# A change to a kernel

A Trainium2 kernel in raw Bass. Each change is traced through the code before it is run; then its result is given, and at the end why.

## The inputs

From the reference program:

~~~python
kernel_name = 'mk_adaln_d2_jaxref_r8_d8c63c'
~~~

The reference program's inputs, by name, type and shape:

~~~text
L0_attn_x: float32 [16, 256, 128]
L0_attn_Wattn: float32 [128, 384]
L0_attn_battn: float32 [384]
L0_attn_Wproj: float32 [128, 128]
L0_attn_bproj: float32 [128]
L0_attn_embk: float32 [128, 8]
L0_attn_embv: float32 [128, 8]
L0_ffn_gate_w: float32 [128, 8]
L0_ffn_c_fc: float32 [8, 128, 512]
L0_ffn_fc_bias: float32 [8, 1, 512]
L0_ffn_c_proj: float32 [8, 512, 128]
L0_ffn_proj_bias: float32 [8, 1, 128]
L0_c: float32 [16, 128]
L0_wmod: float32 [128, 768]
L1_attn_wq: float32 [128, 128]
L1_attn_bq: float32 [128]
L1_attn_wk: float32 [128, 128]
L1_attn_bk: float32 [128]
L1_attn_wv: float32 [128, 128]
L1_attn_bv: float32 [128]
L1_attn_wo: float32 [128, 128]
L1_attn_bo: float32 [128]
L1_attn_wi1: float32 [64, 128]
L1_attn_bi1: float32 [64]
L1_attn_wi2: float32 [1, 64]
L1_attn_bi2: float32 [1]
L1_ffn_Wr: float32 [128, 8]
L1_ffn_br: float32 [8]
L1_ffn_Wi: float32 [8, 128, 512]
L1_ffn_bi: float32 [8, 512]
L1_ffn_Wg: float32 [8, 128, 512]
L1_ffn_bg: float32 [8, 512]
L1_ffn_Wo: float32 [8, 512, 128]
L1_ffn_bo: float32 [8, 128]
L1_ffn_gamma: float32 [8, 128]
L1_ffn_beta: float32 [8, 128]
L1_c: float32 [16, 128]
L1_wmod: float32 [128, 768]
~~~

## The kernel

This version passes the check below. Parts that the changes do not touch are left out, as marked.

~~~python
from contextlib import ExitStack
import concourse.bass as bass
from concourse import mybir
ALU = mybir.AluOpType
ACT = mybir.ActivationFunctionType
AX = mybir.AxisListType
F32 = mybir.dt.float32
I32 = mybir.dt.int32
U32 = mybir.dt.uint32
P = 128
B, T, C, H = 16, 256, 128, 16
HD = C // H
NTOK = B * T
NT = NTOK // P
CH = 512
# ... lines 16 to 23 left out
HALVES = 2 * B
E = 8
def view(ap, offset, dims):
    return bass.AP(ap.tensor, ap.offset + offset, [list(ap.ap[0])] + dims)
def wait(eng, sem, value):
    if isinstance(value, int) and value <= 0:
        return
    eng.wait_ge(sem, value)
def phase_semaphore(nc, k, name):
    sem = nc.alloc_semaphore(name)
# ... lines 34 to 42 left out
        self.eng, self.sem, self.n = eng, sem, 0
# ... lines 44 to 49 left out
        def sb(n, s, dt=F32):
            return ctx.enter_context(nc.sbuf_tensor(n, s, dt))
        def sem(n):
            return phase_semaphore(nc, k, n)
# ... lines 54 to 137 left out
        def sb(n, s, dt=F32):
            return ctx.enter_context(nc.sbuf_tensor(n + name, s, dt))
        def sem(n):
            return phase_semaphore(nc, k, n + name)
        stats = sb("stats", [P, NT, 6])
        moments = sb("moments", [P, NT, 2])
        std, rstd, shift = sb("std", [P, NT]), sb("rstd", [P, NT]), sb("shift", [P, NT])
# ... lines 145 to 151 left out
        turned, stats_ready, var_ready, std_ready = sem("turned"), sem("stats_ready"), sem("var_ready"), sem("std_ready")
# ... lines 153 to 253 left out
GROUPS = H // 4
QUADRANT = 4 * HD
# ... lines 256 to 316 left out
def spread(sp, a, b):
    for z in range(2):
        for t in range(TB):
            at = 64 * z + HD * t
            sp.dma_start(a.q_spread[at:at + HD, b % 2, :, :],
                         bass.AP(a.q_dram.tensor, 64 * z * NTOK + b * T, [[NTOK, HD], [HD * NTOK, 8], [1, T]])
                         ).then_inc(a.spread_in[b % 2], 16)
# ... lines 324 to 332 left out
def rel_project_phase(nc, k, a):
    with ExitStack() as ctx:
        def sem(n):
            return phase_semaphore(nc, k, n)
# ... lines 337 to 339 left out
        q_ready, k_ready, v_ready = sem("q_ready0"), sem("k_ready0"), sem("v_ready0")
# ... lines 341 to 377 left out
        def _(act):
            act.wait_ge(w_in, 48)
            for n in range(NCH):
                act.wait_ge(q_ready, n + 1)
                act.activation(a.qT[:, n * CH:(n + 1) * CH], ps[:, n % 2, :], ACT.Identity,
                               bias=bqk[:, 0:1]).then_inc(q_copied, 1)
# ... lines 384 to 405 left out
def rel_attention_phase(nc, k, a):
    with ExitStack() as ctx:
        def sb(n, s, dt=F32):
            return ctx.enter_context(nc.sbuf_tensor(n, s, dt))
        def sem(n):
            return phase_semaphore(nc, k, n)
        v_diag = sb("v_diag0", [P, 2, 2, H, QUADRANT])
        prob = sb("prob", [P, 2, GROUPS, 2 * T])
        neg_max = sb("neg_max", [P, 2, GROUPS, 2])
        probT = sb("probT", [P, 3, GROUPS, 4, P])
        rel_y = sb("rel_y", [P, 2, 2 * NB, H, 4])
        rden, y_T, upd = sb("rden0", [P, T]), sb("y_T0", [P, 2, T]), sb("upd0", [P, 2, T])
        ps_s = ctx.enter_context(nc.psum_tensor("ps_s", [P, GROUPS, CH], F32))
        ps_t = ctx.enter_context(nc.psum_tensor("ps_t", [P, 2, CH], F32))
        ps_r = ctx.enter_context(nc.psum_tensor("ps_r", [P, CH], F32))
        ps_y = ctx.enter_context(nc.psum_tensor("ps_y", [P, 2, T], F32))
        v_ready, high_clear, low_clear = sem("v_ready"), sem("high_clear"), sem("low_clear")
        score, future_out, maxed, subbed, expd = sem("score"), sem("future_out"), sem("maxed"), sem("subbed"), sem("expd")
        turned, copied, rel_done, rel_masked = sem("turned"), sem("copied"), sem("rel_done"), sem("rel_masked")
        y_done, rden_ready, y_ready, projd, gated, added = (sem(n) for n in ("y_done", "rden_ready", "y_ready", "projd", "gated", "added"))
        block = ctx.enter_context(nc.Block())
        PAIRS = NP * B
        def exists(m):
            return 0 <= m < PAIRS
# ... lines 430 to 453 left out
        def _(pool):
            def values(b):
                wait(pool, y_done, b - 1)
                for ch in range(2):
                    m = pool.tensor_copy(view(v_diag[:, b % 2, ch, 0, :], 0, [[16 * HD, 4], [5 * HD, 4], [1, HD]]),
                                         view(a.v[:, (2 * b + ch) * C:(2 * b + ch + 1) * C], 0, [[QUADRANT, 4], [HD, 4], [1, HD]]))
                m.then_inc(v_ready, 1)
            def add(b):
                pool.wait_ge(gated, b + 1)
                xs = k.xT[:, b * T:(b + 1) * T]
                pool.tensor_tensor(xs, xs, upd[:, b % 2, :], ALU.add).then_inc(added, 1)
# ... lines 465 to 476 left out
        def _(pe):
            def scores(m):
# ... lines 479 to 488 left out
                for s in range(2):
                    for hp in range(2):
                        for i in range(4):
                            for z in range(2):
                                tile = 4 * (2 * j + s) + i
                                at = T + TB * z - TB * tile
                                x = pe.matmul(ps_s[rows(i), 2 * z + hp, s * n:(s + 1) * n],
                                              a.q_rel[64 * z:64 * (z + 1), b % 2, tile, hp, :],
                                              a.e_rel[64 * z:64 * (z + 1), at:at + n], start=False, stop=True,
                                              skip_group_check=True)
                x.then_inc(score, 1)
            def turn(m):
                n = keys(m)
                pe.wait_ge(expd, m + 1)
                t = turns(m)
                for s in range(2):
                    for ch, ks in chunks(m):
                        wait(pe, copied, t - 1)
                        for p in range(GROUPS):
                            at = s * n + ch * P
                            x = pe.transpose(ps_t[0:ks, t % 2, p * P:(p + 1) * P], prob[:, m % 2, p, at:at + ks], k.ident[:, :])
                        x.then_inc(turned, 1)
                        t += 1
# ... lines 512 to 525 left out
            def values(b, half, heads):
# ... lines 527 to 549 left out
            def project(b):
                pe.wait_ge(y_ready, b + 1)
                pe.matmul(ps_y[:, 0, :], a.wproj[:, :], y_T[:, b % 2, :], start=True, stop=True).then_inc(projd, 1)
# ... lines 553 to 572 left out
        def _(dve):
            def shift(m):
# ... lines 575 to 577 left out
                dve.tensor_tensor(edge, edge, view(a.future[:, :, :], 0, [[0, GROUPS], [PAIR, 2], [1, PAIR]]),
                                  ALU.add).then_inc(future_out, 1)
                dve.wait_ge(future_out, m + 1)
                dve.tensor_reduce(neg_max[:, m % 2, :, :], split(ps_s[:, 0, :], m), AX.X, ALU.max, negate=True).then_inc(maxed, 1)
                dve.wait_ge(maxed, m + 1)
                wait(dve, turned, turns(m - 1) if m >= 2 else 0)
                dve.tensor_tensor(split(prob[:, m % 2, 0, :], m), split(ps_s[:, 0, :], m),
                                  view(neg_max[:, m % 2, :, :], 0, [[2, GROUPS], [1, 2], [0, n]]), ALU.add).then_inc(subbed, 1)
            def mask(m):
                b, j = place(m)
                dve.wait_ge(rel_done, m + 1)
                dve.tensor_tensor(rel_y[:, b % 2, 4 * j:4 * j + 4, :, :], ps_r[:, 0:T].rearrange("p (w h t) -> p w h t", w=4, h=H),
                                  view(a.head_mask[:, :], 0, [[0, 4], [0, H], [1, 4]]), ALU.mult).then_inc(rel_masked, 1)
            def normalize(b):
                dve.wait_ge(y_done, b + 1)
                dve.reciprocal(rden[:, :], ps_y[:, 1, :]).then_inc(rden_ready, 1)
                dve.wait_ge(rden_ready, b + 1)
                dve.tensor_tensor(y_T[:, b % 2, :], ps_y[:, 0, :], rden[:, :], ALU.mult).then_inc(y_ready, 1)
            dve.memset(probT[:, 0, :, :, :], 0.0)
            dve.memset(probT[:, 2, :, :, :], 0.0).then_inc(low_clear, 1)
            for m in range(PAIRS + 4):
                b, j = place(m)
                if exists(m):
                    shift(m)
                if exists(m - 2):
                    mask(m - 2)
                if b >= 1 and j == 2:
                    normalize(b - 1)
        @block.scalar
        def _(act):
            def exp(m):
                act.wait_ge(subbed, m + 1)
                p_ = split(prob[:, m % 2, 0, :], m)
                act.activation(p_, p_, ACT.Exp).then_inc(expd, 1)
            def copy(m):
                j = m % NP
                t = turns(m)
                for s in range(2):
                    for ch, ks in chunks(m):
                        act.wait_ge(turned, t + 1)
                        act.activation(probT[0:ks, store(m, ch), :, (2 * j + s) % 4, :],
                                       ps_t[0:ks, t % 2, :].rearrange("p (g c) -> p g c", g=GROUPS), ACT.Copy).then_inc(copied, 1)
                        t += 1
            def gate(b):
                act.wait_ge(projd, b + 1)
                wait(act, added, b - 1)
                act.activation(upd[:, b % 2, :], ps_y[:, 0, :], ACT.Identity, scale=k.mod[:, 0, 2, b:b + 1],
                               bias=a.gate_bias[:, b:b + 1]).then_inc(gated, 1)
            act.wait_ge(low_clear, 1)
            for m in range(PAIRS + 4):
                b, j = place(m)
                if exists(m - 1):
                    copy(m - 1)
                if j == 3 and b >= 1:
                    gate(b - 1)
# ... lines 633 to 639 stand in the diff
    w_rows, wi1_rows, bq, bi1, bi2, wi2, bkv = a.w_rows, a.wi1_rows, a.bq, a.bi1, a.bi2, a.wi2, a.bkv
    def column(name, n):
        return d[name].rearrange("(p o) -> p o", o=1)[0:n, :]
    def beside(block):
        @block.sync
        def _(sp):
            for i, name in enumerate(("wq", "wk", "wv", "wo")):
                sp.dma_start(w_rows[:, i, :], d["L1_attn_" + name]).then_inc(w_in, 16)
            sp.dma_start(wi1_rows[:, :], d["L1_attn_wi1"]).then_inc(w_in, 16)
            sp.dma_start(bq[:, :], column("L1_attn_bq", P), allow_slow_non_contiguous=True).then_inc(w_in, 16)
            sp.dma_start(a.bo[:, :], column("L1_attn_bo", P), allow_slow_non_contiguous=True).then_inc(w_in, 16)
            sp.dma_start(bi1[:, :], column("L1_attn_bi1", C // 2), allow_slow_non_contiguous=True).then_inc(w_in, 16)
            sp.dma_start(wi2[:, :], d["L1_attn_wi2"].rearrange("o p -> p o"), allow_slow_non_contiguous=True).then_inc(w_in, 16)
            sp.dma_start(bi2[:, :], bass.AP(d["L1_attn_bi2"].tensor, 0, [[0, P], [1, 1]]),
                         allow_slow_non_contiguous=True).then_inc(w_in, 16)
            for i, name in enumerate(("bk", "bv")):
                sp.dma_start(bkv[:, i * C:(i + 1) * C],
                             bass.AP(d["L1_attn_" + name].tensor, 0, [[0, P], [1, C]])).then_inc(w_in, 16)
        @block.gpsimd
        def _(pool):
            step = Chain(pool, pool_step)
# ... lines 661 to 678 stand in the diff
def sparse_project_phase(nc, k, a):
    with ExitStack() as ctx:
        def sb(n, s, dt=F32):
            return ctx.enter_context(nc.sbuf_tensor(n, s, dt))
        def sem(n):
            return phase_semaphore(nc, k, n)
        w_in, const_ready, before = a.w_in, a.const_ready, a.before
        w_rows, wi1_rows, bq, bi1, bi2, wi2, bkv = a.w_rows, a.wi1_rows, a.bq, a.bi1, a.bi2, a.wi2, a.bkv
        w_T = sb("w_T1", [P, 3 * C])
        wi1_T = sb("wi1_T", [P, C // 2])
        wi2_rep = sb("wi2_rep", [C // 2, P])
        hid = sb("hid1", [C // 2, 2, CH])
        imp_row = sb("imp_row", [P, NTOK])
        imp_col = sb("imp_col", [P, NT])
        compared = sb("compared", [P, 4, 2, T])
        above = sb("above", [P, NT])
        tied = sb("tied", [P, NT])
        ps = ctx.enter_context(nc.psum_tensor("ps_proj1", [P, 8, CH], F32))
        w_turned, w_copied, wi2_ready = sem("w_turned1"), sem("w_copied1"), sem("wi2_ready")
        q_ready, kv_ready, hid_ready, imp_ready = sem("q_ready1"), sem("kv_ready1"), sem("hid_ready1"), sem("imp_ready1")
        q_copied, kv_copied, hid_copied, imp_copied = sem("q_copied1"), sem("kv_copied1"), sem("hid_copied1"), sem("imp_copied1")
        turned, col_ready, ranked = sem("imp_turned"), sem("col_ready"), sem("ranked")
        block = ctx.enter_context(nc.Block())
        @block.tensor
        def _(pe):
            pe.wait_ge(w_in, 16 * 12)
            for i in range(4):
                pe.transpose(ps[:, 0, i * C:(i + 1) * C], w_rows[:, i, :], k.ident[:, :])
            pe.transpose(ps[:, 1, 0:C // 2], wi1_rows[:, :], k.ident[0:C // 2, 0:C // 2]).then_inc(w_turned, 1)
            pe.wait_ge(w_copied, 3)
            pe.wait_ge(wi2_ready, 1)
            for n in range(NCH + 2):
                if n < NCH:
                    h = k.hT[:, n * CH:(n + 1) * CH]
# ... lines 713 to 715 left out
                    pe.matmul(ps[:, n % 2, :], w_T[:, 0:C], h, start=True, stop=True).then_inc(q_ready, 1)
# ... lines 717 to 730 left out
                if n >= 2:
# ... lines 732 to 737 left out
                    m.then_inc(turned, 1)
        @block.scalar
        def _(act):
            act.wait_ge(w_turned, 1)
            act.activation(w_T[:, :], ps[:, 0, 0:3 * C], ACT.Copy).then_inc(w_copied, 1)
            act.activation(a.wo_T[:, :], ps[:, 0, 3 * C:4 * C], ACT.Copy).then_inc(w_copied, 1)
            act.activation(wi1_T[:, :], ps[:, 1, 0:C // 2], ACT.Copy).then_inc(w_copied, 1)
            for n in range(NCH + 1):
                if n < NCH:
                    act.wait_ge(hid_ready, n + 1)
                    wait(act, imp_ready, n - 1)
                    act.activation(hid[:, n % 2, :], ps[0:C // 2, 4, :], ACT.Relu, bias=bi1[:, 0:1]).then_inc(hid_copied, 1)
                if n >= 1:
                    act.wait_ge(imp_ready, n)
                    act.activation(imp_row[:, (n - 1) * CH:n * CH], ps[:, 5, :], ACT.Identity, bias=bi2[:, 0:1]).then_inc(imp_copied, 1)
        @block.vector
        def _(dve):
            dve.wait_ge(w_in, 16 * 12)
            dve.tensor_scalar(wi2_rep[:, :], k.ones[0:C // 2, :], wi2[:, 0:1], None, ALU.mult).then_inc(wi2_ready, 1)
            dve.tensor_scalar(a.gate_bias[:, :], k.mod[:, 1, 2, :], a.bo[:, 0:1], None, ALU.mult)
            for n in range(NCH + 2):
                if n < NCH:
                    dve.wait_ge(q_ready, n + 1)
                    dve.tensor_scalar(a.qT[:, n * CH:(n + 1) * CH], ps[:, n % 2, :], bq[:, 0:1], QK_SCALE,
                                      ALU.add, ALU.mult).then_inc(q_copied, 1)
                    for g in range(2):
                        u = 2 * n + g
                        dve.wait_ge(kv_ready, u + 1)
                        dve.tensor_tensor(a.kv[:, 2 * u:2 * u + 2, :], ps[:, 2 + u % 2, :].rearrange("p (j c) -> p j c", j=2),
                                          view(bkv[:, :], 0, [[0, 2], [1, 2 * C]]), ALU.add).then_inc(kv_copied, 1)
                if n >= 2:
                    c = n - 2
                    dve.wait_ge(turned, c + 1)
# ... lines 771 to 775 left out
                    dve.nop(nofuse=True)
                    for j in range(4):
                        t = 4 * c + j
                        row = imp_row[:, t // 2 * T:(t // 2 + 1) * T]
                        dve.tensor_scalar(compared[:, j, 0, :], row, imp_col[:, t:t + 1], 0.0, ALU.is_gt, ALU.add,
                                          accum_out=above[:, t:t + 1])
                        m = dve.scalar_tensor_tensor(out=compared[:, j, 1, :], in0=row, scalar=imp_col[:, t:t + 1],
                                                     in1=before[:, t % 2, :], op0=ALU.is_equal, op1=ALU.mult,
                                                     accum_out=tied[:, t:t + 1])
                    m.then_inc(ranked, 1)
            dve.wait_ge(ranked, NCH)
            dve.tensor_tensor(a.rank[:, :], above[:, :], tied[:, :], ALU.add)
def sparse_attention_phase(nc, k, a):
    with ExitStack() as ctx:
        def sb(n, s, dt=F32):
            return ctx.enter_context(nc.sbuf_tensor(n, s, dt))
# ... lines 792 to 1047 stand in the diff
            return ctx.enter_context(nc.sbuf_tensor(n, s, dt))
        a = Place()
# ... lines 1050 to 1056 stand in the diff
            k.hT = tb("hT1", [P, NTOK])
            a.w_rows = tb("w_rows1", [P, 4, C])
            a.wi1_rows, a.wi2, a.bi2 = tb("wi1_rows", [C // 2, C]), tb("wi2", [C // 2, 1]), tb("bi2", [P, 1])
            a.bq, a.bi1, a.bkv = tb("bq1", [P, 1]), tb("bi1", [C // 2, 1]), tb("bkv1", [P, 2 * C])
            a.before = tb("before", [P, 2, T])
            norm_phase(nc, k, "_n10", 1, 0, sparse_tables(nc, d, k, a))
            sparse_project_phase(nc, k, a)
        sparse_attention_phase(nc, k, a)
TOPK = 2
FF = 4 * C
FK = FF // P
# ... lines 1068 to 1072 left out
KT = TOPK * NT
def route_tables(nc, k, r, name, gate_w, gate_b, weights):
# ... lines 1075 to 1078 left out
    def beside(block):
        @block.sync
        def _(sp):
            sp.dma_start(r.w[:, :], gate_w).then_inc(r.w_in, 16)
            if gate_b is not None:
                sp.dma_start(r.bias[:, :], bass.AP(gate_b.tensor, 0, [[0, P], [1, E]])).then_inc(r.w_in, 16)
            for f, (_, b) in enumerate(weights.fc):
                sp.dma_start(r.fc_biases[:, :, f, :], b.rearrange("e (p f) -> p e f", p=P)).then_inc(r.tables_in, 16)
            for i, t in enumerate(weights.rows):
                sp.dma_start(r.out_rows[:, i, :, :], bass.AP(t.tensor, 0, [[0, P], [1, E * C]])).then_inc(r.tables_in, 16)
# ... lines 1089 to 1093 left out
        def _(pool):
            step = Chain(pool, pool_step)
            def count(out, pattern, base=0, channel_multiplier=0):
                step(pool.iota(out, pattern, base=base, channel_multiplier=channel_multiplier,
                               allow_small_or_imprecise_dtypes=True))
            step(pool.memset(r.earlier[:, :], 1.0))
            step(pool.affine_select(out=r.earlier[:, :], in_=r.earlier[:, :], compare_op=ALU.is_gt, fill=0.0, base=0,
                                    pattern=[[1, P]], channel_multiplier=-1))
            count(r.prio[:, :], [[-1, E]], base=E)
            count(r.steps[:, :, :], [[0, E], [XS, MAXT]])
            count(r.lane[:, :], [[1, P]])
            count(r.column[:, :], [[1, SC]])
            count(r.choice_id[:, :], [[P, KT]], base=1, channel_multiplier=1)
            count(r.slot_id[:, :], [[P, SC]], base=TOPK * NTOK + 1, channel_multiplier=1)
            count(r.tile_no[:, :, :], [[1, XTILES], [0, E]])
            pool.sem_inc(r.const_ready, 1)
    return beside
def route_phase(nc, k, r, name, biased, capacity):
    with ExitStack() as ctx:
        def sb(n, s, dt=F32):
            return ctx.enter_context(nc.sbuf_tensor(n + name, s, dt))
        def sem(n):
            return phase_semaphore(nc, k, n + name)
# ... lines 1117 to 1119 left out
        top = sb("top", [P, TOPK, NT])
        best = sb("best", [P, NT])
        gap = sb("gap", [P, NT])
        total = sb("total", [P, KT, E])
        upto = sb("upto", [P, KT, E])
        rank = sb("rank_e", [P, KT, E])
# ... lines 1126 to 1131 left out
        slot = sb("slot_f", [P, KT])
# ... lines 1133 to 1140 left out
        bias, prio, earlier, steps, tile_no = r.bias, r.prio, r.earlier, r.steps, r.tile_no
# ... lines 1142 to 1252 left out
def expert_phase(nc, k, r, name, weights, gated):
# ... lines 1254 to 1256 left out
    with ExitStack() as ctx:
        def sb(n, s, dt=F32):
            return ctx.enter_context(nc.sbuf_tensor(n + name, s, dt))
        def sem(n):
            return phase_semaphore(nc, k, n + name)
# ... lines 1262 to 1273 left out
        ps_o = ctx.enter_context(nc.psum_tensor("ps_o" + name, [P, 2, CH], F32))
        if gated:
# ... lines 1276 to 1280 left out
            exponent_ready, var_ready, inv_ready = sem("exponent_ready"), sem("var_ready"), sem("inv_ready")
# ... lines 1282 to 1287 left out
        g_ready, out_ready, out_read, y_ready = sem("g_ready"), sem("out_ready"), sem("out_read"), sem("y_ready")
# ... lines 1289 to 1291 left out
        def exists(j):
            return not isinstance(j, int) or 0 <= j < XTILES
        def tiles(eng, step, first=0, last=XTILES):
# ... lines 1295 to 1309 left out
            def step(i, s):
                j = UNROLL * i + s
                wait(sp, out_ready, j - UNROLL + 1)
                e = sp.value_load(r.expert[0:1, bass.ds(j, 1)], min_val=0, max_val=E - 1)
                for f, (w, _) in enumerate(weights.fc):
                    sp.dma_start(fc[:, s, f, :], w[bass.ds(e, 1), :, :].rearrange("o p f -> (o p) f")).then_inc(w_in[s], 16)
                sp.dma_start(proj[:, s, :, :], weights.proj[bass.ds(e, 1), :, :].rearrange("o (p f) c -> (o p) f c", p=P)).then_inc(w_in[s], 16)
                sp.dma_start(fc_bias[:, s, :], fc_biases[:, bass.ds(e, 1), :, :]).then_inc(w_in[s], 16)
            tiles(sp, step)
        @block.tensor
        def _(pe):
            def first_layer(i, s):
                n = UNROLL * i + s + 1
                slot, count = ring(i, s, 1)
# ... lines 1324 to 1332 left out
            def turn(i, s):
                n = UNROLL * i + s + 2
                slot, count = ring(i, s, 2)
                pe.wait_ge(x_in[slot], 32 * count)
                wait(pe, x_copied, n)
                for h in range(2):
                    m = pe.transpose(ps_x[:, h * P:(h + 1) * P], x_rows[:, slot, h, :], k.ident[:, :])
                m.then_inc(x_turned, 1)
# ... lines 1341 to 1348 left out
            def step(i, s):
                j = UNROLL * i + s
                if exists(j + 1):
                    first_layer(i, s)
                if exists(j + 2):
                    turn(i, s)
                if exists(j):
                    second_layer(j, s)
            tiles(pe, step, first=-2)
        @block.scalar
        def _(act):
            def step(i, s):
                n = UNROLL * i + s + 1
                if exists(n):
                    slot, _ = ring(i, s, 1)
                    for g in range(2):
                        for l in range(nf):
# ... lines 1366 to 1368 left out
                            for f in (2 * g, 2 * g + 1):
                                m = act.activation(out[:, slot % 2, f, :], ps_h[:, l, g, f % 2, :],
                                                   ACT.Tanh if l else ACT.Gelu, scale=0.5 if l else 1.0,
                                                   bias=fc_bias[:, slot, l * FK + f:l * FK + f + 1])
# ... lines 1373 to 1385 left out
            def gate(n, slot, g):
                dve.wait_ge(act_ready, 4 * n + 2 * g + 2)
                a1 = act1[:, slot, 2 * g:2 * g + 2, :]
                dve.scalar_tensor_tensor(out=a1, in0=act2[:, slot, 2 * g:2 * g + 2, :], scalar=1.0, in1=a1,
                                         op0=ALU.add, op1=ALU.mult).then_inc(g_ready, 1)
# ... lines 1391 to 1428 left out
            def normalize(i, s, gamma, beta):
                j = UNROLL * i + s
                dve.wait_ge(inv_ready, j + 1)
                y_free(i, s)
                for h in range(2):
                    m = dve.scalar_tensor_tensor(out=y[:, s, h, :], in0=cen[:, s % 2, h, :], scalar=moments[:, s % 2, h, 0:1],
                                                 in1=gamma, op0=ALU.subtract, op1=ALU.mult)
                m.then_inc(scaled, 1)
                dve.wait_ge(scaled, j + 1)
                for h in range(2):
                    m = dve.scalar_tensor_tensor(out=y[:, s, h, :], in0=y[:, s, h, :], scalar=inv_std[:, s % 2, h:h + 1],
                                                 in1=beta, op0=ALU.mult, op1=ALU.add)
                m.then_inc(y_ready, 1)
# ... lines 1442 to 1466 left out
            def gather(j, slot):
                pool.wait_ge(token_ready, 1 if isinstance(j, int) and j < UNROLL else j - UNROLL + 2)
                pool.nop(nofuse=True)
                for h in range(2):
                    pool.indirect_dma_start(out=x_rows[:, slot, h, :], out_offset=None, in_=k.h_dram,
                                            in_offset=bass.IndirectOffsetOnAxis(ap=token_now[:, slot, h:h + 1], axis=0)).then_inc(x_in[slot], 16)
# ... lines 1473 to 1496 left out
def combine_phase(nc, k, r, name, layer):
    with ExitStack() as ctx:
        def sb(n, s, dt=F32):
            return ctx.enter_context(nc.sbuf_tensor(n + name, s, dt))
        def sem(n):
            return phase_semaphore(nc, k, n + name)
        got = sb("got", [P, TOPK, NT, C])
        part = sb("part", [P, 2, 4, C])
        both = sb("both", [P, 2, 4, C])
        ps = ctx.enter_context(nc.psum_tensor("ps_comb" + name, [P, 2, CH], F32))
        rows_in = [sem(f"rows_in{n}_") for n in range(NCH)]
        part_ready, both_ready, turned, added = sem("part_ready"), sem("both_ready"), sem("turned"), sem("added")
# ... lines 1509 to 1553 left out
        def sb(n, s, dt=F32):
            return ctx.enter_context(nc.sbuf_tensor(n + name, s, dt))
# ... lines 1556 to 1591 left out
        turned, copied_dve, copied_act, stored = (phase_semaphore(nc, k, n) for n in ("out_turned", "copied_dve", "copied_act", "out_stored"))
# ... lines 1593 to 1620 left out
        def sb(n, s, dt=F32):
            return ctx.enter_context(nc.sbuf_tensor(n, s, dt))
        k = Place()
        k.semaphores = []
        k.ident, k.ones, k.eps = sb("ident", [P, P]), sb("ones", [P, P]), sb("eps", [P, 1])
        k.mod = sb("mod", [P, 2, 6, B])
        k.xT = sb("xT", [P, NTOK])
# ... lines 1628 to 1638 left out
        def sb(n, s, dt=F32):
            return ctx.enter_context(nc.sbuf_tensor(n, s, dt))
# ... lines 1641 to 1646 left out
        a.qT, a.kT, a.v = sb("qT0", [P, NTOK]), sb("kT0", [P, NTOK]), sb("v0", [P, NT * C])
        a.ev, a.e_rel = sb("ev", [P, T * HD]), sb("e_rel", [P, 3 * P])
        a.wproj, a.bproj, a.gate_bias = sb("wproj0", [P, C]), sb("bproj0", [P, 1]), sb("gate_bias0", [P, B])
        a.head_mask, a.t_mask = sb("head_mask", [P, 4]), sb("t_mask", [P, TB])
# ... lines 1651 to 1688 left out
~~~

## The check

Each version is built for the chip and then run in the instruction-level simulator with its race detector on. The run must end, and the outputs must be finite and agree with the reference within bounds. A version can fail by a data race, a semaphore race, a deadlock, NaN or inf, wrong values, a read of memory that it has not written, or a refusal by the build. The simulator fills memory that was never written with NaN and refuses most reads of bytes that still belong to an earlier tile.

## Change 1, to the kernel above

~~~diff
--- before.py
+++ after.py
@@ -633,7 +633,6 @@
                 if exists(m):
                     exp(m)
 KEPT = max(1, int(T * 0.3))
-PARTS = ((0, 6), (6, 6), (12, 4))
 def sparse_tables(nc, d, k, a):
     a.w_in, a.const_ready, pool_step = (phase_semaphore(nc, k, n) for n in ("w_in1", "const_ready3", "pool_step3"))
     w_in, const_ready, before = a.w_in, a.const_ready, a.before
@@ -661,18 +660,13 @@
             step(pool.memset(before[:, :, :], 1.0))
             step(pool.affine_select(out=before[:, :, :], in_=before[:, :, :], compare_op=ALU.is_gt, fill=0.0, base=0,
                                     pattern=[[P, 2], [-1, T]], channel_multiplier=1))
-            m = a.group_mask[:, :, :]
-            step(pool.memset(m, 1.0))
-            step(pool.affine_select(out=m, in_=m, compare_op=ALU.is_ge, fill=0.0, base=0,
-                                    pattern=[[-HD, 4], [1, 4 * HD]], channel_multiplier=0))
-            step(pool.affine_select(out=m, in_=m, compare_op=ALU.is_ge, fill=0.0, base=HD - 1,
-                                    pattern=[[HD, 4], [-1, 4 * HD]], channel_multiplier=0))
-            m = a.head_mask[:, :]
-            step(pool.memset(m, 1.0))
-            step(pool.affine_select(out=m, in_=m, compare_op=ALU.is_ge, fill=0.0, base=0,
-                                    pattern=[[-HD, H]], channel_multiplier=1))
-            step(pool.affine_select(out=m, in_=m, compare_op=ALU.is_ge, fill=0.0, base=HD - 1,
-                                    pattern=[[HD, H]], channel_multiplier=-1))
+            step(pool.memset(a.head_mask[:, :], 1.0))
+            for p in range(4):
+                m = a.head_mask[4 * HD * p:4 * HD * (p + 1), :]
+                step(pool.affine_select(out=m, in_=m, compare_op=ALU.is_ge, fill=0.0, base=0,
+                                        pattern=[[-HD, 4]], channel_multiplier=1))
+                step(pool.affine_select(out=m, in_=m, compare_op=ALU.is_ge, fill=0.0, base=HD - 1,
+                                        pattern=[[HD, 4]], channel_multiplier=-1))
             pool.iota(a.places[:, :], [[1, KEPT]], base=0, channel_multiplier=0,
                       allow_small_or_imprecise_dtypes=True).then_inc(const_ready, 1)
     return beside
@@ -792,256 +786,195 @@
         def sem(n):
             return phase_semaphore(nc, k, n)
         select = sb("select", [P, 2, 2, KEPT])
-        kv_kept = sb("kv_kept", [KEPT, 2, 2 * C])
-        k_diag = sb("k_diag", [P, 2, H * KEPT])
-        v_diag = sb("v_diag", [KEPT, 2, H, 4 * HD])
-        q_now = sb("q_now", [P, 2, T])
-        prob = sb("prob1", [P, 4, H, KEPT])
-        top = sb("top1", [P, 4, H])
-        den = sb("den1", [P, 4, H])
-        rden = sb("rden1", [P, 4, H])
-        probT = sb("probT1", [KEPT, 2, CH])
-        y_T = sb("y_T1", [P, 2, P])
-        upd = sb("upd1", [P, 2, P])
-        ps_s = ctx.enter_context(nc.psum_tensor("ps_s1", [P, 3, CH], F32))
+        k_diag = sb("k_diag", [P, 2, 4, KEPT])
+        v_diag = sb("v_diag", [KEPT, 3, H, 4 * HD])
+        prob = sb("prob1", [P, 2, 4, 4, KEPT])
+        neg_max = sb("neg_max1", [P, 2, 4, 4])
+        probT = sb("probT1", [KEPT, 2, 4, 4, T])
+        row_sum, row_inv = sb("row_sum1", [P, 2, 2, H]), sb("row_inv1", [P, 2, 2, H])
+        inv_wide, inv_y = sb("inv_wide1", [P, 2, 2, H, HD]), sb("inv_y1", [P, T])
+        y_T, upd = sb("y_T1", [P, 2, T]), sb("upd1", [P, 2, T])
+        ps_s = ctx.enter_context(nc.psum_tensor("ps_s1", [P, 4, CH], F32))
+        ps_t = ctx.enter_context(nc.psum_tensor("ps_t1", [P, 2, CH], F32))
+        ps_y = ctx.enter_context(nc.psum_tensor("ps_y1", [P, 2, T], F32))
         ps_g = ctx.enter_context(nc.psum_tensor("ps_g1", [P, CH], F32))
-        ps_t = ctx.enter_context(nc.psum_tensor("ps_t1", [P, 2, CH], F32))
-        ps_y = ctx.enter_context(nc.psum_tensor("ps_y1", [P, CH], F32))
-        ps_o = ctx.enter_context(nc.psum_tensor("ps_o1", [P, CH], F32))
-        selected, gathered, kept, k_turned = sem("selected"), sem("gathered"), sem("kept"), sem("k_turned")
-        k_ready, v_ready, q_ready = sem("k_ready4"), sem("v_ready4"), sem("q_ready4")
-        score, maxed, shifted, expd, summed = sem("score1"), sem("maxed1"), sem("shifted1"), sem("expd1"), sem("summed1")
-        rden_ready, probs, turned, turned_out = sem("rden1_ready"), sem("probs1"), sem("turned1"), sem("turned_out1")
-        pv, y_out, projd, gated, added = sem("pv1"), sem("y_out1"), sem("projd1"), sem("gated1"), sem("added1")
+        selected, gathered, k_ready, v_ready = sem("selected"), sem("gathered"), sem("k_ready4"), sem("v_ready4")
+        score, maxed, subbed, expd, summed = (sem(n) for n in ("score1", "maxed1", "subbed1", "expd1", "summed1"))
+        turned, copied, inv_ready, inv_spread = (sem(n) for n in ("turned1", "copied1", "inv_ready1", "inv_spread1"))
+        y_done, inv_copied, y_ready, projd = (sem(n) for n in ("y_done1", "inv_copied1", "y_ready1", "projd1"))
+        gated, added, cleared = sem("gated1"), sem("added1"), sem("cleared1")
         block = ctx.enter_context(nc.Block())
-        def exists(w):
-            return not isinstance(w, int) or 0 <= w < HALVES
-        def pairs(eng, step):
-            def body(i):
-                for s in range(4):
-                    step(4 * i + s, 2 * i + s // 2, s)
-            body(-1)
-            body(0)
-            with eng.Fori(1, B // 2 - 1) as i:
-                body(i)
-            body(B // 2 - 1)
+        k_at, v_at = 0, P
+        ROUNDS = 2 * B
+        def exists(m):
+            return 0 <= m < ROUNDS
+        def group(p):
+            return slice(4 * HD * p, 4 * HD * (p + 1))
         @block.tensor
         def _(pe):
-            def scores(w, b, s, part):
-                first, count = PARTS[part]
-                if part == 0:
-                    pe.wait_ge(k_ready, b + 1)
-                    pe.wait_ge(q_ready, b + 1)
-                if part < 2:
-                    wait(pe, shifted, 2 * w + part - 1)
-                else:
-                    wait(pe, expd, 3 * w)
-                pe.matmul(ps_s[:, part, 0:count * KEPT], q_now[:, s // 2, (s % 2) * P:(s % 2 + 1) * P],
-                          k_diag[:, s // 2, first * KEPT:(first + count) * KEPT], start=True, stop=True).then_inc(score, 1)
-            def turn(w, s, g):
-                pe.wait_ge(probs, 3 * w + (1, 2, 2, 3)[g])
-                wait(pe, turned_out, 4 * w + g - 1)
-                for h in range(4):
-                    m = pe.transpose(ps_t[0:KEPT, g % 2, h * P:(h + 1) * P], prob[:, s, 4 * g + h, :], k.ident[:, :])
-                m.then_inc(turned, 1)
-            def values(w, b, s, g):
-                pe.wait_ge(turned_out, 4 * w + g + 1)
-                if g == 0:
-                    pe.wait_ge(v_ready, b + 1)
-                    wait(pe, y_out, w - 1)
-                pe.nop(nofuse=True)
-                for h in range(4):
-                    m = pe.matmul(ps_y[4 * HD * g:4 * HD * (g + 1), (s % 2) * P:(s % 2 + 1) * P],
-                                  v_diag[:, s // 2, 4 * g + h, :], probT[:, g % 2, h * P:(h + 1) * P],
-                                  start=h == 0, stop=h == 3)
-                m.then_inc(pv, 1)
-            def project(w, s):
-                pe.wait_ge(y_out, w + 1)
-                wait(pe, gated, w)
-                pe.matmul(ps_o[:, 0:P], a.wo_T[:, :], y_T[:, s % 2, :], start=True, stop=True).then_inc(projd, 1)
-            def step(w, b, s):
-                nb = b + 2
-                ahead = exists(2 * nb)
-                if ahead and s % 2 == 1:
-                    pe.wait_ge(kept, nb + 1)
-                    pe.transpose(ps_g[:, 2 * C:2 * C + KEPT], kv_kept[:, s // 2, 0:C],
-                                 k.ident[0:KEPT, 0:KEPT]).then_inc(k_turned, 1)
-                now, nxt = exists(w), exists(w + 2)
-                ns = (s + 2) % 4
-                if now:
-                    turn(w, s, 0)
-                if nxt:
-                    scores(w + 2, b + 1, ns, 0)
-                if now:
-                    turn(w, s, 1)
-                    values(w, b, s, 0)
-                if nxt:
-                    scores(w + 2, b + 1, ns, 1)
-                if now:
-                    turn(w, s, 2)
-                    values(w, b, s, 1)
-                if ahead and s % 2 == 0:
-                    pe.wait_ge(selected, nb + 1)
-                    wait(pe, kept, nb)
-                    wait(pe, k_ready, nb)
-                    pe.nop(nofuse=True)
-                    for ch in range(2):
-                        m = pe.matmul(ps_g[0:KEPT, 0:2 * C], select[:, s // 2, ch, :],
-                                      a.kv[:, bass.ds(2 * nb + ch, 1), :], start=ch == 0, stop=ch == 1)
-                    m.then_inc(gathered, 1)
-                if nxt:
-                    scores(w + 2, b + 1, ns, 2)
-                if now:
-                    turn(w, s, 3)
-                    values(w, b, s, 2)
-                if exists(w - 1) and exists(w):
-                    project(w - 1, s + 1)
-                if now:
-                    values(w, b, s, 3)
-            pairs(pe, step)
-            project(HALVES - 1, HALVES - 1)
+            def gather(b):
+                pe.wait_ge(selected, b + 1)
+                wait(pe, k_ready, b)
+                wait(pe, v_ready, b)
+                for ch in range(2):
+                    pe.matmul(ps_g[:, k_at:k_at + KEPT], a.kv[:, 2 * b + ch, 0:C], select[:, b % 2, ch, :],
+                              start=ch == 0, stop=ch == 1)
+                for ch in range(2):
+                    m = pe.matmul(ps_g[0:KEPT, v_at:v_at + C], select[:, b % 2, ch, :], a.kv[:, 2 * b + ch, C:2 * C],
+                                  start=ch == 0, stop=ch == 1)
+                m.then_inc(gathered, 1)
+            def scores(m):
+                b, u = m // 2, m % 2
+                pe.wait_ge(k_ready, b + 1)
+                wait(pe, subbed, m)
+                for p in range(4):
+                    x = pe.matmul(ps_s[:, p, 0:4 * KEPT], a.qT[group(p), b * T + u * P:b * T + (u + 1) * P],
+                                  k_diag[group(p), b % 2, :, :], start=True, stop=True)
+                x.then_inc(score, 1)
+            def turn(m, groups):
+                pe.wait_ge(expd, m + 1)
+                for p in groups:
+                    t = 4 * m + p
+                    wait(pe, copied, t - 1)
+                    for h in range(4):
+                        x = pe.transpose(ps_t[0:KEPT, t % 2, h * P:(h + 1) * P], prob[:, m % 2, p, h, :], k.ident[:, :])
+                    x.then_inc(turned, 1)
+            def values(b, heads):
+                pe.wait_ge(copied, 8 * (b + 1))
+                pe.wait_ge(v_ready, b + 1)
+                wait(pe, gated, b)
+                for h in heads:
+                    for p in range(4):
+                        pe.matmul(ps_y[group(p), 0, :], v_diag[:, b % 3, 4 * p + h, :], probT[:, b % 2, p, h, :],
+                                  start=h == 0, stop=h == 3, skip_group_check=True)
+            def denominators(b):
+                pe.wait_ge(inv_spread, b + 1)
+                for u in range(2):
+                    x = pe.transpose(ps_y[:, 1, u * P:(u + 1) * P], inv_wide[:, b % 2, u, :, :], k.ident[:, :])
+                x.then_inc(y_done, 1)
+            def project(b):
+                pe.wait_ge(y_ready, b + 1)
+                pe.matmul(ps_y[:, 0, :], a.wo_T[:, :], y_T[:, b % 2, :], start=True, stop=True).then_inc(projd, 1)
+            gather(0)
+            for m in range(ROUNDS + 3):
+                b, u = m // 2, m % 2
+                if exists(m):
+                    scores(m)
+                if u == 0 and b + 1 < B:
+                    gather(b + 1)
+                if exists(m - 1):
+                    turn(m - 1, (0, 1))
+                if u == 0 and b >= 2:
+                    project(b - 2)
+                if u == 1 and 1 <= b <= B:
+                    values(b - 1, (0, 1))
+                if exists(m - 1):
+                    turn(m - 1, (2, 3))
+                if u == 1 and 1 <= b <= B:
+                    values(b - 1, (2, 3))
+                    denominators(b - 1)
         @block.vector
         def _(dve):
-            def largest(w, s, part):
-                first, count = PARTS[part]
-                r = slice(first, first + count)
-                scores = ps_s[:, part, 0:count * KEPT].rearrange("p (h r) -> p h r", h=count)
-                dve.wait_ge(score, 3 * w + part + 1)
-                dve.tensor_reduce(top[:, s, r], scores, AX.X, ALU.max, negate=part == 2).then_inc(maxed, 1)
-            def shift(w, s, part):
-                first, count = PARTS[part]
-                r = slice(first, first + count)
-                scores = ps_s[:, part, 0:count * KEPT].rearrange("p (h r) -> p h r", h=count)
-                largest(w, s, part)
-                dve.wait_ge(maxed, 3 * w + part + 1)
-                wait(dve, turned, 4 * w - 12)
-                dve.tensor_tensor(prob[:, s, r, :], scores, view(top[:, s, r], 0, [[1, count], [0, KEPT]]),
-                                  ALU.subtract).then_inc(shifted, 1)
-            def total(w, s, part):
-                first, count = PARTS[part]
-                r = slice(first, first + count)
-                dve.wait_ge(expd, 3 * w + part + 1)
-                if part < 2:
-                    dve.tensor_reduce(den[:, s, r], prob[:, s, r, :], AX.X, ALU.add).then_inc(summed, 1)
-                    dve.wait_ge(summed, 2 * w + part + 1)
-                dve.reciprocal(rden[:, s, r], den[:, s, r]).then_inc(rden_ready, 1)
-            def step(w, b, s):
-                nb = b + 2
-                nxt, ns = exists(w + 2), (s + 2) % 4
-                if s % 2 == 1 and exists(2 * nb):
-                    dve.wait_ge(k_turned, nb + 1)
-                    wait(dve, score, 6 * (nb - 1))
-                    dve.tensor_tensor(k_diag[:, s // 2, :].rearrange("p (h r) -> p h r", h=H),
-                                      view(ps_g[:, 2 * C:2 * C + KEPT], 0, [[0, H], [1, KEPT]]),
-                                      view(a.head_mask[:, :], 0, [[1, H], [0, KEPT]]), ALU.mult).then_inc(k_ready, 1)
-                if s % 2 == 0 and exists(2 * nb):
-                    wait(dve, gathered, nb - 1)
-                    dve.nop(nofuse=True)
-                    for ch in range(2):
-                        m = dve.tensor_scalar(select[:, s // 2, ch, :], a.places[:, :],
-                                              a.rank[:, bass.ds(2 * nb + ch, 1)], None, ALU.is_equal)
-                    m.then_inc(selected, 1)
-                if nxt:
-                    shift(w + 2, ns, 0)
-                if exists(w + 1):
-                    total(w + 1, (s + 1) % 4, 2)
-                if nxt:
-                    shift(w + 2, ns, 1)
-                    total(w + 2, ns, 0)
-                    largest(w + 2, ns, 2)
-                    total(w + 2, ns, 1)
-                if exists(w - 1) and exists(w):
-                    add(w - 1, s + 1)
-            def add(w, s):
-                dve.wait_ge(gated, w + 1)
-                xs = k.xT[:, bass.ds(w * P, P)]
-                dve.tensor_tensor(xs, xs, upd[:, s % 2, :], ALU.add).then_inc(added, 1)
-            pairs(dve, step)
-            add(HALVES - 1, HALVES - 1)
+            def spread(b):
+                dve.wait_ge(gathered, b + 1)
+                dve.tensor_tensor(k_diag[:, b % 2, :, :], view(ps_g[:, :], k_at, [[0, 4], [1, KEPT]]),
+                                  view(a.head_mask[:, :], 0, [[1, 4], [0, KEPT]]), ALU.mult).then_inc(k_ready, 1)
+            def shift(m):
+                s = view(ps_s[:, 0, :], 0, [[CH, 4], [KEPT, 4], [1, KEPT]])
+                dve.wait_ge(score, m + 1)
+                dve.tensor_reduce(neg_max[:, m % 2, :, :], s, AX.X, ALU.max, negate=True).then_inc(maxed, 1)
+                dve.wait_ge(maxed, m + 1)
+                wait(dve, turned, 4 * (m - 1))
+                dve.tensor_tensor(prob[:, m % 2, :, :, :], s, view(neg_max[:, m % 2, :, :], 0, [[4, 4], [1, 4], [0, KEPT]]),
+                                  ALU.add).then_inc(subbed, 1)
+            def row_sums(m):
+                dve.wait_ge(expd, m + 1)
+                dve.tensor_reduce(row_sum[:, m // 2 % 2, m % 2, :], prob[:, m % 2, :, :, :].rearrange("p g h r -> p (g h) r"),
+                                  AX.X, ALU.add).then_inc(summed, 1)
+            def invert(b):
+                dve.wait_ge(summed, 2 * (b + 1))
+                dve.reciprocal(row_inv[:, b % 2, :, :], row_sum[:, b % 2, :, :]).then_inc(inv_ready, 1)
+            def normalize(b):
+                dve.wait_ge(y_done, b + 1)
+                dve.tensor_copy(inv_y[:, :], ps_y[:, 1, :]).then_inc(inv_copied, 1)
+                dve.wait_ge(inv_copied, b + 1)
+                dve.tensor_tensor(y_T[:, b % 2, :], ps_y[:, 0, :], inv_y[:, :], ALU.mult).then_inc(y_ready, 1)
+            spread(0)
+            for m in range(ROUNDS + 3):
+                b, u = m // 2, m % 2
+                if u == 0 and b >= 2:
+                    normalize(b - 2)
+                if exists(m):
+                    shift(m)
+                if exists(m - 1):
+                    row_sums(m - 1)
+                if u == 0 and 1 <= b <= B:
+                    invert(b - 1)
+                if u == 0 and b + 1 < B:
+                    spread(b + 1)
         @block.scalar
         def _(act):
-            def exp(w, s, part):
-                first, count = PARTS[part]
-                if part < 2:
-                    act.wait_ge(shifted, 2 * w + part + 1)
-                    p = prob[:, s, first:first + count, :]
-                    act.activation(p, p, ACT.Exp).then_inc(expd, 1)
-                else:
-                    act.wait_ge(maxed, 3 * w + part + 1)
-                    wait(act, turned, 4 * w - 12)
-                    for h in range(count):
-                        m = act.activation(prob[:, s, first + h, :], ps_s[:, part, h * KEPT:(h + 1) * KEPT], ACT.Exp,
-                                           bias=top[:, s, first + h:first + h + 1],
-                                           accum_out=den[:, s, first + h:first + h + 1])
-                    m.then_inc(expd, 1)
-            def copy(w, s, g):
-                act.wait_ge(turned, 4 * w + g + 1)
-                wait(act, pv, 4 * w + g - 1)
-                act.activation(probT[:, g % 2, :], ps_t[0:KEPT, g % 2, :], ACT.Copy).then_inc(turned_out, 1)
-            def gate(w, b, s):
-                act.wait_ge(projd, w + 1)
-                wait(act, added, w - 1)
-                act.nop(nofuse=True)
-                act.activation(upd[:, s % 2, :], ps_o[:, 0:P], ACT.Identity, scale=k.mod[:, 1, 2, bass.ds(b, 1)],
-                               bias=a.gate_bias[:, bass.ds(b, 1)]).then_inc(gated, 1)
-            def step(w, b, s):
-                nb = b + 2
-                now, nxt, ns = exists(w), exists(w + 2), (s + 2) % 4
-                if now:
-                    copy(w, s, 0)
-                if exists(w + 1):
-                    exp(w + 1, (s + 1) % 4, 2)
-                if now:
-                    copy(w, s, 1)
-                if nxt:
-                    exp(w + 2, ns, 0)
-                if now:
-                    copy(w, s, 2)
-                if s % 2 == 0 and exists(2 * nb):
-                    act.wait_ge(gathered, nb + 1)
-                    wait(act, v_ready, nb - 1)
-                    act.activation(kv_kept[:, s // 2, :], ps_g[0:KEPT, 0:2 * C], ACT.Copy).then_inc(kept, 1)
-                if now:
-                    copy(w, s, 3)
-                if nxt:
-                    exp(w + 2, ns, 1)
-                if exists(w - 1) and exists(w):
-                    gate(w - 1, b - (1 - s % 2), s + 1)
-                if now:
-                    act.wait_ge(pv, 4 * w + 4)
-                    wait(act, projd, w - 1)
-                    act.activation(y_T[:, s % 2, :], ps_y[:, (s % 2) * P:(s % 2 + 1) * P], ACT.Copy).then_inc(y_out, 1)
-            pairs(act, step)
-            gate(HALVES - 1, B - 1, HALVES - 1)
+            def split_values(b):
+                act.wait_ge(gathered, b + 1)
+                act.activation(view(v_diag[:, b % 3, 0, :], 0, [[16 * HD, 4], [5 * HD, 4], [1, HD]]),
+                               view(ps_g[0:KEPT, :], v_at, [[4 * HD, 4], [HD, 4], [1, HD]]), ACT.Copy).then_inc(v_ready, 1)
+            def exp(m):
+                act.wait_ge(subbed, m + 1)
+                p_ = prob[:, m % 2, :, :, :]
+                act.activation(p_, p_, ACT.Exp).then_inc(expd, 1)
+            def copy(m, groups):
+                b, u = m // 2, m % 2
+                for p in groups:
+                    t = 4 * m + p
+                    act.wait_ge(turned, t + 1)
+                    act.activation(probT[:, b % 2, p, :, u * P:(u + 1) * P],
+                                   ps_t[0:KEPT, t % 2, :].rearrange("p (h q) -> p h q", h=4), ACT.Copy).then_inc(copied, 1)
+            def gate(b):
+                act.wait_ge(projd, b + 1)
+                wait(act, added, b - 1)
+                act.activation(upd[:, b % 2, :], ps_y[:, 0, :], ACT.Identity, scale=k.mod[:, 1, 2, b:b + 1],
+                               bias=a.gate_bias[:, b:b + 1]).then_inc(gated, 1)
+            act.wait_ge(cleared, 1)
+            split_values(0)
+            for m in range(ROUNDS + 3):
+                b, u = m // 2, m % 2
+                if exists(m - 1):
+                    copy(m - 1, (0, 1))
+                if u == 0 and b >= 2:
+                    gate(b - 2)
+                if exists(m - 1):
+                    copy(m - 1, (2, 3))
+                if exists(m):
+                    exp(m)
+                if u == 0 and b + 1 < B:
+                    split_values(b + 1)
         @block.gpsimd
         def _(pool):
-            def step(w, b, s):
-                nb = b + 2
-                if s % 2 == 0 and exists(2 * (b + 1)):
-                    slot = (s // 2 + 1) % 2
-                    pool.wait_ge(kept, b + 2)
-                    wait(pool, pv, 8 * b)
-                    pool.nop(nofuse=True)
-                    pool.tensor_tensor(view(v_diag[:, slot, 0, :], 0, [[16 * HD, 4], [4 * HD, 4], [1, 4 * HD]]),
-                                       view(kv_kept[:, slot, C:2 * C], 0, [[4 * HD, 4], [0, 4], [1, 4 * HD]]),
-                                       view(a.group_mask[:, 0, :], 0, [[0, 4], [4 * HD, 4], [1, 4 * HD]]),
-                                       ALU.mult).then_inc(v_ready, 1)
-                if s % 2 == 1 and exists(2 * nb):
-                    wait(pool, score, 6 * (nb - 1))
-                    pool.nop(nofuse=True)
-                    pool.tensor_copy(q_now[:, s // 2, :], a.qT[:, bass.ds(nb * T, T)]).then_inc(q_ready, 1)
-                if exists(w + 1):
-                    normalize(w + 1, (s + 1) % 4, 2)
-                if exists(w + 2):
-                    normalize(w + 2, (s + 2) % 4, 0)
-                    normalize(w + 2, (s + 2) % 4, 1)
-            def normalize(w, slot, part):
-                first, count = PARTS[part]
-                r = slice(first, first + count)
-                pool.wait_ge(rden_ready, 3 * w + part + 1)
-                pool.tensor_tensor(prob[:, slot, r, :], prob[:, slot, r, :],
-                                   view(rden[:, slot, r], 0, [[1, count], [0, KEPT]]), ALU.mult).then_inc(probs, 1)
-            pairs(pool, step)
+            def choose(b):
+                wait(pool, gathered, b - 1)
+                for ch in range(2):
+                    m = pool.tensor_scalar(select[:, b % 2, ch, :], a.places[:, :], a.rank[:, 2 * b + ch:2 * b + ch + 1], None,
+                                           ALU.is_equal)
+                m.then_inc(selected, 1)
+            def widen(b):
+                pool.wait_ge(inv_ready, b + 1)
+                wait(pool, y_done, b - 1)
+                pool.tensor_copy(inv_wide[:, b % 2, :, :, :].rearrange("p u h e -> p (u h) e"),
+                                 view(row_inv[:, b % 2, 0, :], 0, [[1, 2 * H], [0, HD]])).then_inc(inv_spread, 1)
+            def add(b):
+                pool.wait_ge(gated, b + 1)
+                xs = k.xT[:, b * T:(b + 1) * T]
+                pool.tensor_tensor(xs, xs, upd[:, b % 2, :], ALU.add).then_inc(added, 1)
+            choose(0)
+            pool.memset(v_diag[:, :, :, :], 0.0).then_inc(cleared, 1)
+            choose(1)
+            for b in range(B + 2):
+                if b >= 1 and b + 1 < B:
+                    choose(b + 1)
+                if 1 <= b <= B:
+                    widen(b - 1)
+                if b >= 2:
+                    add(b - 2)
 def layer1_attention(nc, d, k):
     with ExitStack() as ctx:
         def sb(n, s, dt=F32):
@@ -1050,7 +983,7 @@
         a.qT, a.kv = sb("qT1", [P, NTOK]), sb("kv1", [P, NT, 2 * C])
         a.wo_T, a.bo, a.gate_bias = sb("wo_T", [P, C]), sb("bo1", [P, 1]), sb("gate_bias1", [P, B])
         a.rank, a.places = sb("rank", [P, NT]), sb("places", [P, KEPT])
-        a.group_mask, a.head_mask = sb("group_mask", [KEPT, 4, 4 * HD]), sb("head_mask1", [P, H])
+        a.head_mask = sb("head_mask1", [P, 4])
         with ExitStack() as early:
             def tb(n, s):
                 return early.enter_context(nc.sbuf_tensor(n, s, F32))
~~~

### Trace

1. Hunks in order.
- Hunk 1 drops `PARTS`.
- Hunk 2 drops `group_mask`; `a.head_mask` is built per 32-partition group on Pool.
- Hunk 3 rewrites `sparse_attention_phase`: `k_diag` [P,2,4,76], `v_diag` [76,3,16,32], `prob` [P,2,4,4,76], `probT` [76,2,4,4,256], `row_sum`, `row_inv`, `inv_wide`, `inv_y`; PSUM `ps_s` 4 banks, `ps_t` 2, `ps_y` 1, `ps_g` 1; new semaphores; rounds m = 0..34, b = m//2, u = m%2.
- Hunk 4: `head_mask1` becomes [P,4].

2. Sizes. HD = 8, KEPT = int(76.8) = 76. PSUM: 4+2+1+1 = 8 banks. `scores` writes 4·76 = 304 columns, within one bank. SBUF per partition: `probT` 32768 B, `prob` 9728, `v_diag` 6144, with `qT1` 16 KiB, `kv1` 32 KiB, `xT` 16 KiB; far below 208 KiB.

3. Mask. On slice p, with local channel c, the selects keep c − 8h ≥ 0 and 7 + 8h − c ≥ 0, so head h = c//8. This takes `channel_multiplier` as counting from the slice start; the Trainium skill does not say. Each `step` goes through `Chain`, whose body is left out.

4. `gather(b)`. The k group writes `ps_g[:, 0:76]` as kv^T·select: channels × kept slots. The v group writes `ps_g[0:76, 128:256]`. Does its `start` harm the k group? It clears bits only, and the k group is finished. Both are written before `gathered`. The previous readers are closed by `k_ready` ≥ b and `v_ready` ≥ b.

5. Readers of `ps_g`. DVE `spread(b)`: `dve.wait_ge(gathered, b + 1)`, then reads columns 0..75 on partitions 0..127. ACT `split_values(b)`: `act.wait_ge(gathered, b + 1)`, then reads columns 128..255 on partitions 0..75. `ps_g` is [P, 512] fp32, one 2 KiB bank; quadrants 0, 1, 2 are shared. Is one ordered after the other? For b = 0, `spread(0)` is the first DVE instruction and waits only for `gathered` ≥ 1. `split_values(0)` waits for `cleared` ≥ 1 and `gathered` ≥ 1. The Pool memset is issued right after `choose(0)` and can finish while PE gathers. Neither engine waits on `k_ready` or `v_ready`. Both reads are released by the same increment. The Trainium skill, "PSUM — Partial Sum Buffer", states that two engines on one bank × quadrant collide, a ScalarE read with a VectorE read included, even at disjoint columns, and that the readers get wrong data. The removed code kept these apart: the ACT copy came before `kept`, the PE transpose waited for `kept`, the DVE read waited for `k_turned`. That chain is gone. For b+1 in round m = 2b the same pair repeats: DVE after `shift(m)`, ACT after `exp(m)`, which waits only for `subbed`. An unordered bank conflict stands.

6. `select` slot b%2. `choose(b)` waits `gathered` ≥ b−1, meaning gather(b−2) is complete. `a.rank` and `a.places` come from earlier blocks.

7. `k_diag` slot. `spread(b+1)` waits for gather(b+1), which PE issues after `scores(2b)`; matmuls complete in order, so `scores(2b−1)`, the last reader of slot (b−1)%2, is done. `scores(2b+1)` reads the other slot.

8. `v_diag` slot b%3. `split_values(b+1)` overwrites the slot of batch b−2. `values(b−2)` is issued at m = 2b−1, gather(b+1) at m = 2b; `gathered` ≥ b+2 closes it. The view puts head (g,i) at 128g + 40i = (4g+i)·32 + 8i, source 128 + 32g + 8i; the rest stays zero from the memset, guarded by `cleared`.

9. `ps_s`. `scores(m)` waits `subbed` ≥ m, the last DVE read of round m−1. The four row-tile matmuls go to four separate banks, so no two of them meet in one bank × quadrant. `neg_max` write and read are split by `maxed`.

10. `prob` slot m%2. `shift(m)` waits `turned` ≥ 4(m−1): all transposes of round m−2 are done (m = 2 needs 4). `row_sums(m−2)` read the slot earlier on DVE, at round m−1; at round m the wait on `maxed` ≥ m+1 follows it on the same FIFO queue. `row_sums` and `turn` both wait `expd`.

11. `ps_t`. t = 4m+p waits `copied` ≥ t−1, so copy t−2 of the same bank is done. ACT reads bank t%2 while PE writes the other.

12. `probT` slot b%2. Copy of round 2b (t = 8b) waits `turned` ≥ 8b+1. `turn(2b, (0,1))` is issued at m = 2b+1, after `values(b−2)` at m = 2b−1; closed by PE order. `values(b−1)` at m = 2b+1 reads the other slot after `copied` ≥ 8b.

13. `ps_y`, one bank. `values(b)` waits `gated` ≥ b, which follows project(b−1), which follows `y_ready`, so both DVE reads of batch b−1 are done. Each p writes its own quadrant with `start=h == 0`; quadrants are independent. `denominators` comes after all 16 matmuls, so clearing bits costs nothing. `normalize` waits `y_done`; `project` waits `y_ready`; `gate` waits `projd`. No overlap of engines here. Partition c of the transposed `inv_wide` is (h, e), matching channel 8h+e.

14. `row_sum`, `row_inv`, `inv_wide`. `invert(b)` waits `summed` ≥ 2b+2. `invert(b)` overwrites the slot that `widen(b−2)` read; `normalize(b−2)` came earlier on DVE behind `y_done` ≥ b−1, which needed `inv_spread`. `widen(b)` waits `y_done` ≥ b−1. `upd` is held by `added` ≥ b−1.

15. Progress. PE m = 0: `scores(0)` needs `spread(0)`; `gather(1)` needs `choose(1)`, which has no wait. m = 2: `gather(2)` needs `choose(2)` (`gathered` ≥ 1) and `v_ready` ≥ 2, given at ACT m = 0. m = 3: `values(0)` needs `copied` ≥ 8, given at ACT m = 2; `denominators(0)` needs `widen(0)`, after `invert(0)` at DVE m = 2. m = 4: `gather(3)` needs `choose(3)`, issued after `widen(0)`; `project(0)` needs `normalize(0)`, first at DVE m = 4. Pool b = 2: `widen(1)` needs `invert(1)` at DVE m = 4, which needs `turned` ≥ 12 and `expd` ≥ 4; `turn(2)` ran at PE m = 3. `gated` ≥ 1 for `values(1)` comes at ACT m = 4. End: m = 33 gives `values(15)`, m = 34 gives `normalize(15)`, `project(15)`, `gate(15)`; Pool b = 17 gives `add(15)`. No cycle appears.

16. Weighing. SBUF slot reuse, counts and layouts close. The channel origin in step 3 is unsettled and would show only in the final values. The one open fault is step 5: a VectorE read and a ScalarE read of bank `ps_g`, unordered for all 16 batches, first at batch 0. Some doubt remains whether the detector reports a read against a read. The forecast is a PSUM bank conflict, ahead of a pass.

Verdict before the run: it fails with a data race (chance of passing: 35 in 100).

### Result

The version failed with a data race.

~~~text
PsumBankConflict: PSUM bank conflict (core 0): Activation READ(ps_g1) and the earlier DVE READ(ps_g1) both use PSUM bank 7, partitions 0-31, and nothing orders them: the earlier instruction is DVE instruction #1022 and engine Activation is only synchronized with DVE instructions through #1021.
Prior Instruction I-15591 : DVE TensorTensor wait:S[gathered]>=1 out=[dt.float32@k_diag_set:[[608, 128], [1, 304]]] in=[dt.float32@ps_g1_set:[[512, 128], [0, 4], [1, 76]], dt.float32@head_mask1_set:[[4, 128], [1, 4], [0, 76]]] op=AluOpType.mult  update:S[k_ready4]++1
Current Instruction I-15944 : ACT Activation wait:S[gathered]>=1 out=[dt.float32@v_diag_set:[[1536, 76], [128, 4], [40, 4], [1, 8]]] in=[dt.float32@ps_g1_set+128:[[512, 76], [1, 128]], 0, 1, 0] func=ActivationFunctionType.Copy  update:S[v_ready4]++1
~~~

## Trying a fix

Step 5 of the trace found this. Activation I-15944 is `split_values`, DVE I-15591 is `spread`; both start on `gathered` ≥ 1 and read `ps_g1`, bank 7. The repair must order the pair for every batch. `split_values` can wait for `k_ready`, which `spread` already increments, so no new semaphore is needed.

~~~diff
--- before.py
+++ after.py
@@ -917,4 +917,5 @@
             def split_values(b):
                 act.wait_ge(gathered, b + 1)
+                act.wait_ge(k_ready, b + 1)
                 act.activation(view(v_diag[:, b % 3, 0, :], 0, [[16 * HD, 4], [5 * HD, 4], [1, HD]]),
                                view(ps_g[0:KEPT, :], v_at, [[4 * HD, 4], [HD, 4], [1, HD]]), ACT.Copy).then_inc(v_ready, 1)
~~~

`k_ready` ≥ b+1 means `spread(b)` has finished its read. The next `spread` follows a gather that waits for `v_ready`, so the reverse order closes too. In round m = 2b, `spread(b+1)` needs only `shift(m)`, `row_sums(m-1)`, `invert(b-1)`, `normalize(b-2)` and `gather(b+1)`, none of which waits for `split_values(b+1)`; no cycle arises. Left over is the channel origin of the sliced `head_mask` selects, which could still give wrong values. Chance of passing: 86 in 100.

The patched version passed the check.

The run confirms that ordering the two reads of `ps_g` suffices in the check; the patched version was not run on a chip. The patch cures the fault. It gives up the overlap of `spread(b)` with `split_values(b)`, and `split_values(b)` now also waits for the DVE instructions ahead of `spread(b)`, such as `row_sums` and `invert`. The kept wait on `gathered` adds no order, since `k_ready` ≥ b+1 already implies it. `spread(b)` could instead wait for `v_ready` ≥ b+1; no run tested that.

## Why change 1 failed

The deciding rule is in the Trainium skill, "PSUM — Partial Sum Buffer": two engines must not be on one bank × quadrant at once, a read against a read included, even at disjoint columns. By that page a chip is harmed when the reads overlap: it raises `PSUM_COLLISION` and the readers mostly get wrong data.

In the earlier kernel the PE transpose waited for ACT's `kept` and DVE's read for `k_turned`; the rewrite dropped that chain.

The trace in hindsight. The forecast was right. Step 5 decided it, with the pair, the semaphore and the batch that the message names.

The result settles step 16's doubt: the detector reports a read against a read. Step 3 rested on an assumption about the origin of `channel_multiplier` and on the left-out body of `Chain`; the patched version keeps those lines and passes, which bears the assumption out in the simulator. Step 6 took `a.rank` and `a.places` as ordered by block boundaries without a printed wait. The trace named no second fault, and the run of the patched version showed none.

To carry over. When a rewrite lets two engines access one PSUM bank × quadrant, check that a chain of waits orders the two accesses, also where both are reads; a shared wait on their producer does not order them, and disjoint columns do not separate them.
